# A change to a kernel

A Trainium2 kernel in Tile for eight cores. Each change is traced through the code before it is run; then its result is given, and at the end why.

## The inputs

From the reference program:

~~~python
kernel_name = 'mk_adj_resnorm_d1_adj_r2_2981d6'
_drawn_inputs = setup_float32
def setup_float32(seed: int=0):
    np.random.seed(seed)
    _w = jnp.asarray
    def _rec_inputs():
        import jax
        import jax.numpy as jnp
        _gk = jax.random.key(0)
        x = -0.000929 + 1 * jax.random.normal(jax.random.fold_in(_gk, 1), (8192, 64), jnp.float32)
        _w = (1.0 + jnp.arange(8192, dtype=jnp.float32)) ** (-0.5)
        _w = _w / _w.mean()
        _pij = jnp.clip(0.00195312 * _w[:, None] * _w[None, :], 0.0, 1.0)
        _a = jax.random.uniform(jax.random.fold_in(_gk, 2), (8192, 8192)) < _pij
        _a = jnp.logical_or(_a, jnp.eye(8192, dtype=bool))
        _af = _a.astype(jnp.float32)
        _af = _af * jax.random.uniform(jax.random.fold_in(_gk, 3), (8192, 8192), jnp.float32, 0.05, 1)
        adj = _af
        return (x, adj)
    x, adj = _rec_inputs()
    def _L0_gnn_setup():
        import jax, jax.numpy as jnp
        import numpy as np
        N = 8192
        F_IN = 64
        F_OUT = 64
        key = jax.random.key(0)
        k1, k2, k3 = jax.random.split(key, 3)
        inp = jax.random.normal(k1, (N, F_IN), dtype=jnp.float32)
        adj = jax.random.uniform(k2, (N, N), dtype=jnp.float32)
        limit = np.sqrt(6.0 / (F_IN + F_OUT)).astype(np.float32)
        W = jax.random.uniform(k3, (F_IN, F_OUT), dtype=jnp.float32, minval=-limit, maxval=limit)
        b = jnp.zeros((F_OUT,), dtype=jnp.float32)
        return {'input': inp, 'adj': adj, 'W': W, 'b': b}
    _L0_gnn_all = _L0_gnn_setup()
    _L0_gnn_in = {k: v for k, v in _L0_gnn_all.items() if k in ('W', 'b')}
    del _L0_gnn_all
    return {'x': x, 'adj': adj, 'L0_gnn_W': _L0_gnn_in['W'], 'L0_gnn_b': _L0_gnn_in['b']}
def setup_float32(seed=0):
    import zlib
    import numpy as np
    out = dict(_drawn_inputs(seed))
    spreads = {'L0_gnn_b': (0.0, 0.1)}
    factors = {}
    for name, (base, spread) in spreads.items():
        noise = np.random.default_rng([zlib.crc32(name.encode()), seed]).standard_normal(out[name].shape)
        drawn = base * np.exp(spread * noise) if base else spread * noise
        out[name] = jnp.asarray(drawn.astype(out[name].dtype))
    for name, factor in factors.items():
        out[name] = (out[name] * factor).astype(out[name].dtype)
    return out
def setup_inputs():
    return {k: jnp.asarray(v).astype(jnp.bfloat16) for k, v in setup_float32(0).items()}
~~~

## The kernel

This version passes the check below.

~~~python
import concourse.bass as bass
from concourse import mybir
from concourse.libnrt import PhysicalAddress, get_dma_mask_from_physical, logical_to_physical_core_id
from concourse.masks import make_identity
BF = mybir.dt.bfloat16
F32 = mybir.dt.float32
ALU = mybir.AluOpType
ACTF = mybir.ActivationFunctionType
F, R = 64, 8
ROWS = 1024
HALF = 4096
SEG = HALF // 4
P = 128
U = 256
NU = SEG // U
REGIONS = [(0, 4, 0), (512, 2, 4), (768, 1, 6), (896, 1, 7)]
PASSES = [(0, (0,)), (0, (1, 2, 3)), (1, (0,)), (1, (1,)), (1, (2,)), (1, (3,))]
PARTS = [(rb, 0, 4) for rb in range(4)]
LAST = [(0, 0, 4), (1, 0, 2), (1, 2, 2), (2, 0, 2), (3, 0, 2), (2, 2, 1), (3, 2, 1), (2, 3, 1), (3, 3, 1)]
AT_ONCE = (2, 3)
def input_shard_spec():
    return {"adj": (("core_a", "core_b"), "hbm"), "x": ("hbm", None)}
def kernel(tc, ins, outs):
    nc = tc.nc
    x, adj, W, b = ins["x"], ins["adj"], ins["L0_gnn_W"], ins["L0_gnn_b"]
    out = outs[0]
    pid = nc.gpsimd.partition_id()
    spid = nc.sync.partition_id()
    apid = nc.scalar.partition_id()
    ET = mybir.EngineType
    NPASS = len(PASSES)
    NTS = [sum(REGIONS[rg][1] for rg in p[1]) for p in PASSES]
    def base(side):
        v = spid % 2
        return ROWS * v if side else ROWS - ROWS * v
    with (
        tc.sbuf_pool(name="const", bufs=1) as cp,
        tc.sbuf_pool(name="adjp", bufs=4) as ap_,
        tc.sbuf_pool(name="tsb", bufs=3) as tp,
        tc.sbuf_pool(name="zsb", bufs=3) as zp,
        tc.sbuf_pool(name="small", bufs=4) as sp,
        tc.psum_pool(name="acc", bufs=2) as accp,
        tc.psum_pool(name="fin", bufs=3) as finp,
        tc.psum_pool(name="h", bufs=1) as hp,
        tc.psum_pool(name="warm", bufs=1) as wp,
    ):
        xs = cp.tile([P, NU, 4, 2, F], BF, name="xs")
        for a in range(4):
            nc.scalar.dma_start(
                out=xs[32 * a:32 * a + 32].rearrange("q u b e f -> q u (b e f)"),
                in_=x[SEG * a:SEG * (a + 1), :].rearrange("(u q g) f -> q u (g f)", u=NU, q=32))
        ident = cp.tile([P, P], BF, name="ident")
        make_identity(nc, ident[:])
        sel = cp.tile([P, 2, R, 32], BF, name="sel")
        nc.gpsimd.memset(sel[:], 0.0)
        for side in range(2):
            for r in range(R):
                if r % 2 == r // 4:
                    a = r % 4 if side else r % 4 ^ 1
                    nc.gpsimd.tensor_copy(sel[:, side, r], ident[:, 32 * a:32 * a + 32])
        WIN = {4: (65, 65 + P), 2: (3, 3 + P), 1: (7, 7 + 2 * P)}
        wins = {}
        for T, (c, w) in WIN.items():
            wins[T] = cp.tile([P, 2, w], BF, name=f"win{T}")
            nc.gpsimd.memset(wins[T][:], 0.0)
            for side in range(2):
                st = 8 // T
                nc.gpsimd.tensor_copy(
                    wins[T][:, side, c:c + 31 * st + 1:st],
                    sel[:, side].rearrange("p r q -> p (r q)")[:, bass.ds(pid * 32, 32)])
        WWb = cp.tile([P, F], BF, name="WWb")
        nc.gpsimd.dma_start(out=WWb[0:F, :], in_=W[:, :])
        nc.gpsimd.dma_start(out=WWb[F:2 * F, :], in_=W[:, :])
        WD = cp.tile([P, P], BF, name="WD")
        nc.gpsimd.memset(WD[:], 0.0)
        for e in range(2):
            nc.gpsimd.dma_start(out=WD[F * e:F * e + F, F * e:F * e + F], in_=W[:, :])
        hs = {u: cp.tile([P, 4, 2, F], BF, name=f"hs{u}") for u in AT_ONCE}
        bz = cp.tile([P, 2, 4, F], BF, name="bz")
        nc.gpsimd.memset(bz[:], 0.0)
        for t in range(4):
            nc.gpsimd.dma_start(out=bz[0:1, 1, t], in_=b[:].rearrange("(o f) -> o f", o=1))
        ones = cp.tile([P, P], BF, name="ones")
        nc.gpsimd.memset(ones[:], 1.0)
        eps = cp.tile([P, 1], F32, name="eps")
        nc.gpsimd.memset(eps[:], 1e-5)
        root = cp.tile([P, 1], F32, name="root")
        nc.scalar.activation(root[:], eps[:], ACTF.Sqrt, bias=eps[:], scale=1.0)
        evs = [cp.tile([P, R, REGIONS[0][1], F], BF, name="ev0")[:]]
        obs = [evs[0][:, 0]]
        for i, (r0, T, _) in enumerate(REGIONS[1:]):
            evs.append(nc.dram_tensor(f"ev{i + 1}", [R, P * T, F], BF)[:, :, :])
        obs.append(cp.tile([P, REGIONS[1][1], F], BF, name="ob1")[:])
        ob2 = cp.tile([P, 2, 1, F], BF, name="ob2")
        obs += [ob2[:, 0], ob2[:, 1]]
        gate = cp.tile([P, 1], BF, name="gate")
        give = {g: cp.tile([P, NTS[g], F], BF, name=f"give{g}") for g in range(NPASS) if not PASSES[g][0]}
        take = {g: cp.tile([P, NTS[g], F], BF, name=f"take{g}") for g in give}
        GROUPS = [(0, (1, 4)), (0, (4, R))] + [(j, (1, R)) for j in range(1, len(REGIONS))]
        def slot(j, r):
            return evs[j][r, :, :] if j else evs[j][:, r]
        def mine(g, t):
            return obs[PASSES[g][1][0]][:, t, :]
        def tiles(g):
            first = REGIONS[PASSES[g][1][0]][2]
            return [(rg, REGIONS[rg][2] - first, REGIONS[rg][2], REGIONS[rg][1]) for rg in PASSES[g][1]]
        steps = [(g, rg, t, t0 + t) for g in range(NPASS) for rg, t0, _, T in tiles(g) for t in range(T)]
        fins, mvs = {}, {}
        def load(i):
            g, rg, t, _ = steps[i]
            r0, T, _ = REGIONS[rg]
            A = ap_.tile([P, 4, SEG], BF, name="A")
            src = adj[bass.ds(base(PASSES[g][0]) + r0, P * T), :].rearrange("(rb r t) (a c) -> t rb a r c", rb=4, t=T, a=4)
            for rb, u0, n in LAST if i == len(steps) - 1 else PARTS:
                c0 = u0 * U
                nc.sync.dma_start(out=A[:, rb, c0:c0 + n * U], in_=src[t, rb, :, :, c0:c0 + n * U])
            return A
        def turn(A, T, rb, u0, n):
            src = A[:, rb, u0 * U:(u0 + n) * U].bitcast(F32).rearrange("p (k q b) -> p k b q", k=n, b=4)
            nc.vector.transpose(T[:, rb, u0:u0 + n], src)
        def multiply(acc, T, rbs, u0, n, units=NU):
            Tb = T[:, rbs].bitcast(BF).rearrange("p rb k b (r e) -> p k b e rb r", e=2)
            out = acc[:, 32 * rbs.start:32 * rbs.stop].rearrange("p (rb r) -> p rb r", r=32)
            for k in range(u0, u0 + n):
                for bb in range(4):
                    for e in range(2):
                        nc.tensor.matmul(
                            out[64 * e:64 * e + 64], lhsT=xs[:, k, bb, e, :], rhs=Tb[:, k, bb, e],
                            start=(k == 0 and bb == 0), stop=(k == units - 1 and bb == 3))
        def make_h(u):
            xt = hp.tile([P, 4, P], BF, name="xt")
            for i in range(4):
                nc.tensor.transpose(xt[:, i], xs[:, u, i].rearrange("p e f -> p (e f)"), ident[:])
            XT = zp.tile([P, 4, P], BF, name="XT")
            nc.scalar.copy(XT[:], xt[:])
            ho = hp.tile([P, 4, P], F32, name="ho")
            for i in range(4):
                nc.tensor.matmul(ho[:, i], lhsT=XT[:, i], rhs=WD[:], start=True, stop=True)
            nc.scalar.copy(hs[u][:].rearrange("p b e f -> p b (e f)"), ho[:])
        def residual(g):
            side = PASSES[g][0]
            for rg, t0, _, T in tiles(g):
                r0 = REGIONS[rg][0]
                c = WIN[T][0]
                out = fins[g][:, t0:t0 + T].rearrange("p t f -> p (t f)")
                for u in range(r0 // U, (r0 + P * T - 1) // U + 1):
                    for i in range(8 // T):
                        st = c + (U * u - r0) // T * -1 - i
                        nc.tensor.matmul(
                            out, lhsT=wins[T][:, side, st:st + P],
                            rhs=xs[:, u].rearrange("p b e f -> p (b e f)")[:, T * i * F:T * (i + 1) * F], start=False, stop=False)
        def fin_pre(g):
            NT, side = NTS[g], PASSES[g][0]
            fins[g] = finp.tile([P, 4, F], F32, name="fin")
            out = fins[g][:, 0:NT].rearrange("p t f -> p (t f)")
            nc.tensor.matmul(out, lhsT=ones[:], rhs=bz[:, side, 0:NT].rearrange("p t f -> p (t f)"), start=True, stop=False)
            residual(g)
        def fin_take(g):
            NT, k = NTS[g], tiles(g)[0][2]
            t = next(t for t in take if PASSES[g][1][0] in PASSES[t][1])
            k -= tiles(t)[0][2]
            nc.tensor.matmul(
                fins[g][:, 0:NT].rearrange("p t f -> p (t f)"), lhsT=ident[:],
                rhs=take[t][:, k:k + NT].rearrange("p t f -> p (t f)"), start=False, stop=False)
        def fin_w(i, Z):
            g, _, _, t = steps[i]
            if t == 0 and PASSES[g][0]:
                if g < NPASS - 1:
                    fin_take(g)
            nc.tensor.matmul(fins[g][:, t], lhsT=Z[:], rhs=WWb[:], start=False, stop=t == NTS[g] - 1)
        junk = wp.tile([P, 512], F32, name="junk")
        def keep_warm(k):
            for _ in range(k):
                nc.tensor.matmul(junk[:], lhsT=ident[:], rhs=xs[:, 0].rearrange("p b e f -> p (b e f)"), start=True, stop=True)
        def fin_begin(g):
            NT = NTS[g]
            mv = sp.tile([P, NT, 2], F32, name="mv")
            st = sp.tile([P, NT, 6], F32, name="st")
            sd = sp.tile([P, NT], F32, name="sd")
            mvs[g] = (mv, st, sd)
        def fin_stats(g, t):
            nc.vector.bn_stats(mvs[g][1][:, t, :], fins[g][:, t])
        def fin_aggr(g, lo, hi):
            mv, st, sd = mvs[g]
            for t in range(lo, hi):
                nc.vector.bn_aggr(mv[:, t, :], st[:, t, :])
        def fin_root(g):
            mv, st, sd = mvs[g]
            nc.scalar.activation(sd[:], mv[:, :, 1], ACTF.Sqrt, bias=eps[:], scale=1.0)
        def fin_scale(g):
            mv, st, sd = mvs[g]
            rs = sp.tile([P, NTS[g]], F32, name="rs")
            nm = sp.tile([P, NTS[g]], F32, name="nm")
            nc.vector.reciprocal(rs[:], sd[:])
            nc.vector.scalar_tensor_tensor(nm[:], mv[:, :, 0], -1.0, rs[:], op0=ALU.mult, op1=ALU.mult)
            mvs[g] = (nm, rs)
        def fin_act(g):
            NT = NTS[g]
            xc = sp.tile([P, F], F32, name="xc")
            sm, ng, sq, sd, rs, nm = (sp.tile([P, NT], F32, name=k) for k in ("sm", "ng", "sq", "sd", "rs", "nm"))
            for t in range(NT):
                nc.scalar.activation(xc[:], fins[g][:, t], ACTF.Identity, accum_out=sm[:, t:t + 1])
            nc.scalar.activation(ng[:], sm[:], ACTF.Identity, scale=-1.0 / F)
            for t in range(NT):
                nc.scalar.activation(xc[:], fins[g][:, t], ACTF.Square, bias=ng[:, t:t + 1], accum_out=sq[:, t:t + 1])
            nc.scalar.activation(sd[:], sq[:], ACTF.Sqrt, bias=eps[:], scale=1.0 / F)
            mvs[g] = (ng, sd, rs, nm)
        def fin_scale_neg(g):
            ng, sd, rs, nm = mvs[g]
            nc.vector.reciprocal(rs[:], sd[:])
            nc.vector.tensor_tensor(nm[:], ng[:], rs[:], op=ALU.mult)
            mvs[g] = (nm, rs)
        def fin_norm(g, lo=0, hi=None):
            nm, rs = mvs[g]
            for t in range(lo, hi or NTS[g]):
                nc.scalar.activation(mine(g, t), fins[g][:, t], ACTF.Identity, bias=nm[:, t:t + 1], scale=rs[:, t:t + 1])
        def fin_tail(g):
            mv, st, sd = mvs[g]
            xc = sp.tile([P, F], F32, name="xc")
            nc.vector.tensor_scalar(xc[:], fins[g][:, 0], mv[:, 0, 0:1], None, ALU.subtract)
            rs = sp.tile([P, 1], F32, name="rs")
            nc.vector.reciprocal(rs[:], sd[:])
            nc.vector.tensor_scalar(mine(g, 0), xc[:], rs[:], None, ALU.mult)
        def arms():
            for arm in tc.SwitchCoreId([ET.Pool]):
                first, rank = arm.logical - arm.logical % R, arm.logical % R
                phys = [logical_to_physical_core_id(first + r, arm.node_id_4, trn_type="TRN2") for r in range(R)]
                yield arm, rank, phys
        def send(cc, arm, phys, rank, to, dst, src, sem):
            at = PhysicalAddress.from_phys(phys[to], node_id=arm.node_id_4)
            assert at.rid == arm.pa.rid
            cc.remote_dma(dst, src, remote_sem=sem, pid=at.pnc, routing_id=at.rid,
                          dma_engine_mask=get_dma_mask_from_physical(phys[rank], phys[to]))
        def incs(phys, frm, to):
            return sum(bin(get_dma_mask_from_physical(phys[r], phys[to])).count("1") for r in frm)
        ov = out[:, :].rearrange("(r n) f -> r n f", r=R)
        def rows(j):
            r0, T, _ = REGIONS[j]
            return ov[:, r0:r0 + P * T, :]
        with tc.collective(replica_groups=[list(range(8))], shared_outs=evs + [t[:] for t in take.values()], sems=len(GROUPS) + len(take)) as cc:
            with tc.manual_schedule(engines={ET.DVE, ET.PE, ET.Activation, ET.SP}):
                ends = {g: max(i for i, st in enumerate(steps) if st[0] == g) for g in range(NPASS)}
                hooks = {}
                def hook(i, rb, fn, *args):
                    hooks.setdefault((i, rb), []).append(lambda: fn(*args))
                g, i = 2, ends[2] + 1
                hook(i, 1, fin_begin, g)
                for k in range(4):
                    hook(i + (k + 1) // 4, (k + 1) % 4, fin_stats, g, k)
                hook(i + 1, 1, fin_aggr, g, 0, 2)
                hook(i + 1, 2, fin_aggr, g, 2, 4)
                hook(i + 1, 2, fin_root, g)
                hook(i + 1, 3, fin_scale, g)
                hook(i + 1, 3, fin_norm, g, 0, 2)
                hook(i + 2, 1, fin_norm, g, 2, 4)
                g, i = 3, ends[3] + 1
                hook(i, 0, fin_act, g)
                hook(i, 3, fin_scale_neg, g)
                hook(i, 3, fin_norm, g)
                hook(i + 1, 0, fin_act, 4)
                Z = None
                for i, (g, _, _, t) in enumerate(steps):
                    final = i == len(steps) - 1
                    A = load(i)
                    T = tp.tile([P, 4, NU, 4, 32], F32, name="T")
                    acc = accp.tile([P, P], F32, name="acc")
                    Zn = zp.tile([P, P], BF, name="Z")
                    if i:
                        fin_w(i - 1, Z)
                        p = steps[i - 1][0]
                        if p != g and not PASSES[p][0]:
                            nc.scalar.copy(give[p][:], fins[p][:, 0:NTS[p]])
                            sem = cc.sems[len(GROUPS) + list(take).index(p)]
                            for arm, rank, phys in arms():
                                send(cc, arm, phys, rank, rank ^ 1, take[p][:], give[p][:], sem)
                                cc.wait_inc(sem, incs(phys, [rank ^ 1], rank), acquire=[take[p][:]])
                    if final:
                        fin_take(g)
                    else:
                        keep_warm(3)
                    for k, (rb, u0, n) in enumerate(LAST if final else PARTS):
                        if final and rb > 1 and u0 in AT_ONCE:
                            if rb == 2:
                                Tl = tp.tile([P, 4, 2, 32], F32, name="Tl")
                            nc.vector.transpose(
                                Tl[:, :, rb - 2], A[:, rb, u0 * U:(u0 + 1) * U].bitcast(F32).rearrange("p (q b) -> p b q", b=4))
                            if rb == 3:
                                Tb = Tl[:].bitcast(BF).rearrange("p b rb (r e) -> p b e (rb r)", e=2)
                                for bb in range(4):
                                    for e in range(2):
                                        nc.tensor.matmul(
                                            fins[g][64:P, 0], lhsT=Tb[:, bb, e], rhs=hs[u0][:, bb, e], start=False, stop=False)
                                h = 64 * AT_ONCE.index(u0)
                                nc.tensor.matmul(
                                    fins[g][h:h + 64, 0], lhsT=Zn[:, h:h + 64], rhs=WWb[:], start=False, stop=True)
                            continue
                        turn(A, T, rb, u0, n)
                        if rb % 2:
                            multiply(acc, T, slice(rb - 1, rb + 1), u0, n, AT_ONCE[0] if final and rb == 3 else NU)
                            if i == len(steps) - 2 and rb == 1:
                                keep_warm(2)
                        if final and rb == 1 and u0 + n == NU:
                            nc.scalar.copy(Zn[:, 0:64], acc[:, 0:64])
                            acc = accp.tile([P, P], F32, name="acc")
                        if final and (rb, u0) == (1, 0):
                            gated = A[:, rb, 0:1]
                        if final and rb == 3:
                            nc.scalar.copy(Zn[:, 64:P], acc[:, 64:P])
                        for fn in hooks.get((i, k), []):
                            fn()
                    if final:
                        fin_scale_neg(g - 1)
                        fin_norm(g - 1)
                        break
                    nc.scalar.copy(Zn[:], acc[:])
                    Z = Zn
                    if i < len(AT_ONCE):
                        make_h(AT_ONCE[i])
                    if t == 0:
                        fin_pre(g)
                    if i == len(steps) - 3:
                        fin_pre(NPASS - 1)
                fin_begin(NPASS - 1)
                fin_stats(NPASS - 1, 0)
                fin_aggr(NPASS - 1, 0, 1)
                fin_root(NPASS - 1)
                fin_tail(NPASS - 1)
                r0 = REGIONS[-2][0]
                nc.scalar.dma_start(
                    out=ov[0, r0:r0 + 2 * P].rearrange("(t p) f -> p t f", p=P), in_=ob2[:, :, 0], cond=(apid == 0))
                nc.sync.dma_start(out=rows(1)[0].rearrange("(p t) f -> p t f", p=P), in_=obs[1], cond=(spid == 0))
            nc.gpsimd.tensor_copy(gate[:], gated)
            for arm, rank, phys in arms():
                if rank == 0:
                    for sem, (j, (lo, hi)) in zip(cc.sems, GROUPS):
                        cc.wait_inc(sem, incs(phys, range(lo, hi), 0), acquire=[slot(j, slice(lo, hi))])
                else:
                    for sem, (j, (lo, hi)) in zip(cc.sems, GROUPS):
                        if lo <= rank < hi:
                            to = slot(j, rank)
                            to = to.rearrange("(p t) f -> p t f", p=P) if j else to
                            send(cc, arm, phys, rank, 0, to, obs[j], sem)
            for lo, hi in ((0, 4), (4, R)):
                nc.sync.dma_start(
                    out=rows(0)[lo:hi].rearrange("r (p t) f -> p r (t f)", p=P),
                    in_=evs[0][:, lo:hi].rearrange("p r t f -> p r (t f)"), cond=(spid == 0))
            for j in range(1, len(REGIONS)):
                nc.sync.dma_start(
                    out=rows(j)[1:].rearrange("r n f -> r (n f)"),
                    in_=evs[j][1:].rearrange("r n f -> r (n f)"), cond=(spid == 0))
~~~

## The check

Each version is built for the chip and then run in the instruction-level simulator with its race detector on. The run must end, and the outputs must be finite and agree with the reference within bounds. A version can fail by a data race, a semaphore race, a deadlock, NaN or inf, wrong values, a read of memory that it has not written, or a refusal by the build. The simulator fills memory that was never written with NaN and refuses most reads of bytes that still belong to an earlier tile. Tile gives a tile its slot at its first write; tiles of one tag take their slots in the order in which the code first writes them, while other ready work may be reordered; a deadlock over slots is found when the kernel is built.

## Change 1, to the kernel above

~~~diff
--- before.py
+++ after.py
@@ -16,7 +16,7 @@
 REGIONS = [(0, 4, 0), (512, 2, 4), (768, 1, 6), (896, 1, 7)]
 PASSES = [(0, (0,)), (0, (1, 2, 3)), (1, (0,)), (1, (1,)), (1, (2,)), (1, (3,))]
 PARTS = [(rb, 0, 4) for rb in range(4)]
-LAST = [(0, 0, 4), (1, 0, 2), (1, 2, 2), (2, 0, 2), (3, 0, 2), (2, 2, 1), (3, 2, 1), (2, 3, 1), (3, 3, 1)]
+LAST = [(0, 0, 2), (0, 2, 2), (1, 0, 2), (1, 2, 2), (2, 0, 2), (3, 0, 2), (2, 2, 1), (3, 2, 1), (2, 3, 1), (3, 3, 1)]
 AT_ONCE = (2, 3)
 def input_shard_spec():
     return {"adj": (("core_a", "core_b"), "hbm"), "x": ("hbm", None)}
@@ -82,6 +82,8 @@
             nc.gpsimd.dma_start(out=bz[0:1, 1, t], in_=b[:].rearrange("(o f) -> o f", o=1))
         ones = cp.tile([P, P], BF, name="ones")
         nc.gpsimd.memset(ones[:], 1.0)
+        unit = cp.tile([P, 2], F32, name="unit")
+        nc.gpsimd.memset(unit[:], 1.0)
         eps = cp.tile([P, 1], F32, name="eps")
         nc.gpsimd.memset(eps[:], 1e-5)
         root = cp.tile([P, 1], F32, name="root")
@@ -205,10 +207,14 @@
                 nc.scalar.activation(xc[:], fins[g][:, t], ACTF.Square, bias=ng[:, t:t + 1], accum_out=sq[:, t:t + 1])
             nc.scalar.activation(sd[:], sq[:], ACTF.Sqrt, bias=eps[:], scale=1.0 / F)
             mvs[g] = (ng, sd, rs, nm)
-        def fin_scale_neg(g):
+        def fin_scale_neg(g, eng=nc.vector):
             ng, sd, rs, nm = mvs[g]
-            nc.vector.reciprocal(rs[:], sd[:])
-            nc.vector.tensor_tensor(nm[:], ng[:], rs[:], op=ALU.mult)
+            if eng is nc.gpsimd:
+                eng.tensor_tensor(rs[:], unit[:, 0:NTS[g]], sd[:], op=ALU.divide)
+                eng.tensor_tensor(nm[:], ng[:], sd[:], op=ALU.divide)
+            else:
+                eng.reciprocal(rs[:], sd[:])
+                eng.tensor_tensor(nm[:], ng[:], rs[:], op=ALU.mult)
             mvs[g] = (nm, rs)
         def fin_norm(g, lo=0, hi=None):
             nm, rs = mvs[g]
@@ -255,7 +261,7 @@
                 hook(i + 2, 1, fin_norm, g, 2, 4)
                 g, i = 3, ends[3] + 1
                 hook(i, 0, fin_act, g)
-                hook(i, 3, fin_scale_neg, g)
+                hook(i, 3, fin_scale_neg, g, nc.gpsimd)
                 hook(i, 3, fin_norm, g)
                 hook(i + 1, 0, fin_act, 4)
                 Z = None
@@ -289,10 +295,12 @@
                                 for bb in range(4):
                                     for e in range(2):
                                         nc.tensor.matmul(
-                                            fins[g][64:P, 0], lhsT=Tb[:, bb, e], rhs=hs[u0][:, bb, e], start=False, stop=False)
-                                h = 64 * AT_ONCE.index(u0)
-                                nc.tensor.matmul(
-                                    fins[g][h:h + 64, 0], lhsT=Zn[:, h:h + 64], rhs=WWb[:], start=False, stop=True)
+                                            fins[g][64:P, 0], lhsT=Tb[:, bb, e], rhs=hs[u0][:, bb, e], start=False,
+                                            stop=u0 == AT_ONCE[-1] and bb == 3 and e == 1)
+                                if u0 == AT_ONCE[0]:
+                                    for h in (0, 64):
+                                        nc.tensor.matmul(
+                                            fins[g][h:h + 64, 0], lhsT=Zn[:, h:h + 64], rhs=WWb[:], start=False, stop=h == 0)
                             continue
                         turn(A, T, rb, u0, n)
                         if rb % 2:
~~~

### Trace

1. Hunks in diff order, without judgement.
 - `LAST`: `(0, 0, 4)` becomes `(0, 0, 2), (0, 2, 2)`. This touches the last `load`, the last step's `turn` calls on `A` and `T`, and the index `k` used by `hooks`.
 - `unit`: a new `[P, 2]` F32 tile in pool `const`, memset to 1.0 by gpsimd.
 - `fin_scale_neg`: gains `eng`. The gpsimd branch writes `rs` and `nm` with two `divide` operations; the other branch keeps reciprocal and multiply.
 - `hook(i, 3, fin_scale_neg, g, nc.gpsimd)`: pass 3's scale moves from DVE to Pool.
 - Last step matmuls: both `Zn` products are issued after the `u0 == 2` unit. The `stop` of partitions 64 to 127 moves to the last `hs` product of unit 3. The bank is that of `fins[5]`.

2. Step numbering. `NTS` is 4, 4, 4, 2, 1, 1, so `steps` has 16 entries. Pass 2 is steps 8 to 11, pass 3 is 12 and 13, pass 4 is 14, pass 5 is 15. The changed `LAST` acts only at i = 15.

3. Does the split still cover row block 0? In `load`, the two entries give c0 = 0 and c0 = 512, each `n * U` = 512 columns, so `A[:, 0, 0:1024]` is filled once. In `turn`, n = 2 gives 512 BF, which bitcasts to 256 F32 = 2 x 32 x 4; the rearranged source is `[P, 2, 4, 32]` and `T[:, 0, 0:2]` has that shape. The second entry writes `T[:, 0, 2:4]`. These are the forms that `(1, 0, 2)` and `(1, 2, 2)` already use for row block 1. First reader: `multiply` at `(1, 0, 2)` takes `T[:, 0:2]` for k = 0, 1; the next at `(1, 2, 2)` takes k = 2, 3. Both halves are written before either reader in program order.

4. Does the longer list shift a hook? The last step now has ten entries, k = 0 to 9. The hook keys are (12, 1) and onward up to (14, 3), plus `hook(i + 1, 0, fin_act, 4)` = (15, 0). Key 0 now runs after the turn of `(0, 0, 2)` instead of the whole block. `fin_act(4)` reads `fins[4][:, 0]`, whose last product comes from `fin_w(14, Z)` at the top of step 15, ahead of the hook in code. No other hook lies in step 15. The tests `(rb, u0) == (1, 0)` for `gated` and `rb == 1 and u0 + n == NU` for the first `Zn` copy still match one entry each.

5. `unit`: 2 F32 is 8 bytes per partition before padding, in a layout whose largest pools are `A` at 4 x 8192 and `T` at 3 x 8192 bytes; growth is trivial. The memset covers all of it, and the only reader slices `0:NTS[g]` = `0:2` for g = 3.

6. The branch. `hooks` calls `fn(*args)`, so `fin_scale_neg(3, nc.gpsimd)` runs with `eng is nc.gpsimd`. Whether that attribute yields one object each time is not printed; if it did not, the call would fall to `eng.reciprocal` on Pool. The call at the end of step 15, `fin_scale_neg(g - 1)`, keeps DVE.

7. Operands on Pool: `rs`, `nm`, `ng`, `sd`, `unit` are all SBUF tiles from `sp` or `cp`, F32, `[P, 2]`. No PSUM operand appears, which matters because the Trainium skill on PSUM says GpSimd cannot touch it. Is `divide` a legal Pool operation? The Trainium skill does not say; its GPSIMD page describes elementwise `tensor_tensor` as ordinary fp32 work on each core's own 16 partitions. The printed lines give nothing against it, and a small build risk remains.

8. Values: `rs = 1 / sd`, `nm = ng / sd`. `ng` is `-sum / F`, so `nm` equals the former `ng * rs` up to rounding. `sd` is the square root of variance plus 1e-5, so never zero. `sd` and `ng` are written by ScalarE in `fin_act` at hook (14, 0), and Tile orders Pool after them. The two divides read nothing of each other.

9. Slots in `sp`, four per tag. Tag `rs` is first written by passes 2, 3, 4, 5: four tiles, no reuse. `nm` has three, `sd` four (2, 3, 4, 5), `ng` two, `xc` three. A changed writer engine therefore creates no slot wait.

10. Can Pool and ScalarE wait on each other? ScalarE's `fin_norm(3)` at (14, 3) now waits for Pool. Ahead of that on Pool are the exchanges at steps 4 and 8, whose `wait_inc` needs the peer's send of `give[0]` or `give[1]`; the peer sends at its own step 4 or 8 without needing step 14 of anyone. Pool is outside `manual_schedule`, so could `tensor_copy(gate[:], gated)` be queued first? It needs only the load of `A` at step 15, which reuses the slot of step 11, released by DVE work well before. The final arms read `obs[1]`, written by `fin_norm(3)`, so dependencies keep that block after the divides. No cycle forms.

11. PSUM slots: `fin` has three. The first writes run 0, 1, 2, 3, 5 (at i = 13), 4 (end of step 14). Pass 4 needs pass 2's slot, freed by `fin_norm(2, 2, 4)` at (14, 1), which precedes the new Pool wait in ScalarE order. The chain is open-ended, not circular.

12. Last step products. After `(3, 0, 2)`, `multiply` stops at k = 1 because `units` is 2, and `nc.scalar.copy(Zn[:, 64:P], acc[:, 64:P])` follows in that entry. `Zn[:, 0:64]` was copied at `(1, 2, 2)`. Then `(2, 2, 1), (3, 2, 1)` issue eight `hs[2]` products and, since `u0 == 2`, the products for h = 0 and h = 64. Both `Zn` halves are therefore written before those reads; moving h = 64 earlier passes no missing copy.

13. Is any product lost or doubled? For u0 = 2: eight products plus two `Zn` products; for u0 = 3: eight products and no `Zn`. The former code had one `Zn` product per unit, so the sum is the same. All carry `start=False`, so none clears bits. Partitions 0 to 63 end with `stop` at h = 0; 64 to 127 end at u0 = 3, bb = 3, e = 1. Does a product after the h = 0 stop matter? It writes `fins[g][64:P]`, other quadrants, and the Trainium skill says `last_mm` has no observable effect. No product follows the last stop.

14. `fin_stats(5, 0)` reads `fins[5][:, 0]` after the loop, with Tile ordering DVE after the last PE write. ScalarE's reads of `acc` and `fins[4]` use other tiles, so other banks.

15. Weighing: no step reached a failure. The riskiest new access is the early read `lhsT=Zn[:, h:h + 64]` with h = 64, closed by the copy `Zn[:, 64:P]` in entry `(3, 0, 2)`, two entries earlier. The remaining doubt is the build's acceptance of `divide` on Pool. The forecast is that the version should pass.

Verdict before the run: it passes the check (chance of passing: 85 in 100).

### Result

The version was refused by the build.

~~~text
AssertionError: tensor_tensor on nc.gpsimd: divide with in0 dt.float32, in1 dt.float32 and out dt.float32 has no Pool-engine datapath: with a floating-point out the Pool engine runs only pow, or add, subtract and mult on floating-point inputs (neuron-cc: NCC_IBIR766 "the Pool engine only supports pow/add/subtract/mult for float TensorTensor", or NCC_IXCG966 / NCC_IXCG083 when in0 is a 32- or 64-bit integer); use nc.vector.tensor_tensor
~~~

## Trying a fix

The message refuses a `tensor_tensor` on `nc.gpsimd` whose op is `divide` and whose in0, in1 and out are all float32: with a floating-point out, Pool runs only pow, add, subtract and mult. `hook(i, 3, fin_scale_neg, g, nc.gpsimd)` selects the branch in which `rs` is `unit` divided by `sd` and `nm` is `ng` divided by `sd`. Both lines carry the same illegal op. Step 7 left this open as a small build risk. A repair has to supply the reciprocal of `sd` on Pool from an allowed op, so that the scale stays off DVE. With the constant tile holding -1.0, `pow` of `sd` to that exponent gives `rs`, and `mult` of `ng` and `rs` gives `nm`. Other printed compute calls on `nc.gpsimd` are memsets and copies, without this slip.

~~~diff
--- before.py
+++ after.py
@@ -84,5 +84,5 @@
         nc.gpsimd.memset(ones[:], 1.0)
         unit = cp.tile([P, 2], F32, name="unit")
-        nc.gpsimd.memset(unit[:], 1.0)
+        nc.gpsimd.memset(unit[:], -1.0)
         eps = cp.tile([P, 1], F32, name="eps")
         nc.gpsimd.memset(eps[:], 1e-5)
@@ -211,6 +211,6 @@
             ng, sd, rs, nm = mvs[g]
             if eng is nc.gpsimd:
-                eng.tensor_tensor(rs[:], unit[:, 0:NTS[g]], sd[:], op=ALU.divide)
-                eng.tensor_tensor(nm[:], ng[:], sd[:], op=ALU.divide)
+                eng.tensor_tensor(rs[:], sd[:], unit[:, 0:NTS[g]], op=ALU.pow)
+                eng.tensor_tensor(nm[:], ng[:], rs[:], op=ALU.mult)
             else:
                 eng.reciprocal(rs[:], sd[:])
~~~

Both ops are now on the message's list for float operands. `sd` is positive, so its power -1 is finite and equals the reciprocal up to rounding. `nm` now reads `rs`, which Tile orders after the `pow`, on the same partitions. No tile is added. The remaining risks are the attribute name `ALU.pow`, its operand order, and a scheduling or ordering fault that the refusal hid. They look small beside the cured refusal. Chance of passing: 86 in 100.

The patched version passed the check.

The run confirms that the build takes `pow` and `mult` here and that the values stay within bounds; the patched version was not run on a chip, and whether the moved scale or the new product order helps was not shown. The patch cures the fault and keeps the scale on Pool. It gives up the independence of the two operations, since `nm` now reads `rs`. The default `nc.vector` path was another place to mend.

## Why change 1 failed

The deciding rule comes from the message: for a floating-point output, what Pool can run depends on the operation, not only on dtype and memory. Before the change these lines were safe because `fin_scale_neg` ran `reciprocal` and an `ALU.mult` on `nc.vector`, and no arithmetic on `rs` or `nm` went to Pool.

On a chip. The build refuses this version, so no program exists and nothing reaches a chip.

The trace in hindsight. Step 7 went wrong. It asked "Is `divide` a legal Pool operation?" and leaned on "ordinary fp32 work" in `tensor_tensor`, although the worked case of the GPSIMD page is an add and establishes nothing for divide. It closed on "The printed lines give nothing against it". Step 15 named the very doubt, yet ranked it below a pass.

The printed code gave a hint, not proof: the existing path computes `nc.vector.reciprocal` and then `ALU.mult`, and the kernel's Pool work has no float division.

Step 10's result, that no cycle forms, is borne out by the patched version, which keeps the scale on Pool and ended its run. Its premise is false where it places the `wait_inc` of steps 4 and 8 ahead of the divides on Pool: as called here, `cc.wait_inc` only declares a count and holds no engine, and this core's later accesses of `take[p]` wait for it. Step 11's order of `fin` writes, 0, 1, 2, 3, 5, 4, is right.

To carry over. When a change moves a `tensor_tensor` to `nc.gpsimd`, check the operation itself against what Pool runs for that output dtype: for a float output the builder accepts only pow, or add, subtract and mult on float inputs.
